# A change to a kernel

A Trainium2 kernel in raw Bass. Each change is traced through the code before it is run; then its result is given, and at the end why.

## The inputs

From the reference program:

~~~python
kernel_name = 'mk_vit_tower_d2_tok_img768_r4_d709d2'
~~~

The reference program's inputs, by name, type and shape:

~~~text
x: float32 [64, 3, 64, 64]
L0_tok_gamma: float32 [3840]
L0_tok_beta: float32 [3840]
L0_tok_W: float32 [3840, 192]
L0_tok_b: float32 [192]
L0_attn_qkv_w: float32 [576, 192]
L0_attn_qkv_b: float32 [576]
L0_attn_out_w: float32 [192, 192]
L0_attn_out_b: float32 [192]
L0_ffn_router_w: float32 [192, 8]
L0_ffn_router_b: float32 [8]
L0_ffn_w1: float32 [8, 192, 288]
L0_ffn_b1: float32 [8, 288]
L0_ffn_w2: float32 [8, 288, 192]
L0_ffn_b2: float32 [8, 192]
L1_attn_ln1_w: float32 [192]
L1_attn_ln1_b: float32 [192]
L1_attn_ln2_w: float32 [192]
L1_attn_ln2_b: float32 [192]
L1_attn_decay: float32 [192]
L1_attn_first: float32 [192]
L1_attn_Wk_a: float32 [192, 192]
L1_attn_Wv_a: float32 [192, 192]
L1_attn_Wr_a: float32 [192, 192]
L1_attn_Wo_a: float32 [192, 192]
L1_attn_Wk_f: float32 [768, 192]
L1_attn_Wv_f: float32 [192, 768]
L1_attn_Wr_f: float32 [192, 192]
L1_ffn_Wg: float32 [8, 192]
L1_ffn_bg: float32 [8]
L1_ffn_Wqkv: float32 [576, 192]
L1_ffn_bqkv: float32 [576]
L1_ffn_Wproj: float32 [192, 192]
L1_ffn_bproj: float32 [192]
L1_ffn_A: float32 [8, 16, 192]
L1_ffn_ba: float32 [8, 16]
L1_ffn_Bm: float32 [8, 576, 16]
L1_ffn_bb: float32 [8, 576]
~~~

## The kernel

This version passes the check below. Parts that the changes do not touch are left out, as marked.

~~~python
import math
from contextlib import ExitStack
import numpy as np
from concourse import mybir
F32 = mybir.dt.float32
F16 = mybir.dt.float16
ALU = mybir.AluOpType
ACT = mybir.ActivationFunctionType
AX = mybir.AxisListType.X
P = 128
C = 192
CB = C - P
SEQ = 16
NT = 8
TOK = NT * P
HALF = TOK // 2
SH = HALF // SEQ
HD = 16
HA, HB = P // HD, CB // HD
NH = HA + HB
E = 8
HID = 288
NCH = E * HID // P
KF = 768
PIX = 768
FEAT = 960
PDIM = 3840
WS = 16.0
EPS = 1e-5
BIG = 1e38
GROUPS = ((294, 5), (294, 5), (168, 4), (12, 3), (192, 1))
K_ID = 0
K_HM = K_ID + P
K_HMB = K_HM + HA
K_AM = K_HMB + HB
K_BNW = K_AM + SEQ
K_TRI = K_BNW + 30
K_N = K_TRI + E * E
C_QB0, C_B1, C_LN1WA, C_LN1WB, C_LN1BA, C_LN1BB, C_LN2WA, C_LN2WB, C_LN2BA, C_LN2BB, C_DECA, C_DECB, \
    C_FIRA, C_FIRB, C_BA, C_QB1 = 0, 5, 23, 24, 25, 26, 27, 28, 29, 30, 31, 32, 33, 34, 35, 36
C_N = 41
R_OUT, R_RT, R_PJ, R_GT, R_N = 0, C, C + E, 2 * C + E, 2 * C + 2 * E
LATE = {}
_at = 0
for _name, _width in (("kvr", 3 * C), ("wo", C), ("kf", KF), ("wr", C), ("gate", E), ("la", P),
                      ("qkv1", 3 * C), ("proj", C)):
    LATE[_name] = _at
    _at += _width
LATE_N = _at
EARLY = {"qkv0": 0, "out0": 3 * C, "router": 4 * C}
EARLY_N = 4 * C + E
FULL_N = 6 * C + 3 * C + 3 * C
# ... lines 53 to 59 stand in the diff
        self.bank, self.before, self.done, self.release = {}, {}, {}, {}
        self.latest, self.count, self.total = {}, {}, 0
    def add(self, name, bank=None, by=None, at=None, counted=True):
        if bank is None:
            bank = self.total % 8
        self.bank[name] = bank
        self.before[name] = self.latest.get(bank)
        self.latest[bank] = name
        if by == "order":
            self.release[name] = None
            return
        by = by or f"bank_free{bank}"
        self.count[by] = at or self.count.get(by, 0) + 1
        self.release[name] = (by, self.count[by])
        if counted:
            self.total += 1
            self.done[name] = self.total
def plan_fills():
    f = Fills()
    def busy(name):
        f.add(("busy", name), by="order")
    def gated(hf):
        busy(("ce", hf))
        f.add(("ce", hf))
        f.add(("la", hf), by="hw_ready", at=2 * hf + 1)
    def norm(phase, pairs=range(4)):
        for pr in pairs:
            if phase.startswith("mix"):
                f.add(("x", phase, pr), by="xf_ready")
            else:
                f.add(("x", phase, pr), by="x_ready", at=4 * PHASES.index(phase) + pr + 1)
    for t in range(NT + 1):
        if t < NT:
            f.add(("tokT", t, 0))
            f.add(("tokT", t, 1), by="tokx_ready")
        if t == 0:
            f.add("beta")
        if t:
            f.add(("tok", t - 1))
        if t in (4, 6, 8):
            norm("attn0", (t // 2 - 2,))
    def attention(a):
        for step, hf in ATTENTION_ORDER:
            if a == 0 and (step, hf) == ("st", 0):
                norm("attn0", (3,))
                busy("st")
            if a == 1 and (step, hf) == ("values1", 0):
                gated(1)
            if a == 1 and (step, hf) == ("st", 0):
                norm("attn1", (2, 3))
            if a == 1 and (step, hf) == ("values0", 0):
                f.add(("router1", 1))
            if a == 0 and (step, hf) == ("pj", 1):
                norm("moe", (0, 1))
            if (step, hf) in (("pt", 1), ("pj", 1)) or a == 1 and step == "qkv":
                busy((step, a, hf))
            if step == "qkv":
                for s in SLOTS:
                    f.add(("qkv", a, hf, s[0]), by="qkv_ready")
            elif step in ("values0", "values1"):
                for g in range(4):
                    f.add(("va", a, hf, int(step[-1]), g), by="v_dve_ready" if g % 2 == 0 else "v_act_ready")
                f.add(("vb", a, hf, int(step[-1])), by="v_act_ready")
            else:
                for i in range(4 if step in ("st", "ot") else 2):
                    f.add((step, a, hf, i), by={"st": "st_ready", "pt": "pt_ready", "ot": "os_ready"}.get(step))
    attention(0)
# ... lines 127 to 133 stand in the diff
                f.add(("x", "moe", 3), bank=7, by="x_ready", at=8)
            if u in LEFT:
                f.add(("hl", LEFT[u]), bank=5 + 2 * (u % 2), by="left_gelu")
                f.add(("g", LEFT[u]), bank=4 + 2 * (u % 2))
        if u:
            for pr in range(2):
                f.add(("y", u - 1, pr), bank=4 + 2 * ((u - 1) % 2) + pr)
            if u in (2, 6):
                f.add(("ct", u // 4), bank=unit_chunks(u)[0][0] % 4, by="ct_ready")
            if u == 3:
                f.add(("router0", 1), bank=unit_chunks(u)[0][0] % 4)
            if u == UNITS - 1:
                for pr in range(2):
                    f.add(("x", "mix1", pr), bank=pr, by="xf_ready")
            if u - 2 in LEFT:
                for pr in range(2):
                    f.add(("z", LEFT[u - 2], pr), bank=4 + 2 * (u % 2) + pr)
    def kvr(*names):
        for name in names:
            f.add(name, by="kvr_ready")
    kvr(("k", 0), ("v", 0))
    busy("mix1")
    norm("mix1", (2, 3))
    busy("k")
    kvr(("k", 1))
    for b in range(3):
        for i in range(2):
            f.add(("gap", b, i), by="gap_read")
        if b == 0:
            kvr(("k", 2))
        for i in range(3):
            f.add(("over", b, i), by="ew_ready")
        if b < 2:
            kvr(("v", b + 1))
    kvr(("r", 0), ("r", 1), ("r", 2))
    for b in range(3):
        f.add(("num", b))
        f.add(("den", b))
    for pr in range(4):
        if pr == 2:
            busy("wo")
        f.add(("wo", pr))
    norm("mix2", (0, 1))
    busy("kf")
    for m in range(6):
        if m == 3:
            norm("mix2", (2, 3))
        f.add(("kf", 0, m), by="relu_ready")
    for pr in range(2):
        f.add(("r", 0, pr), by="tanh_ready")
    for m in range(6):
        f.add(("kf", 1, m), by="relu_ready")
    for pr in range(2):
        f.add(("kv", 0, pr))
    for pr in range(2):
        f.add(("r", 1, pr), by="tanh_ready")
    for pr in range(2):
        f.add(("kv", 1, pr))
    norm("attn1", (0, 1))
    busy("router1")
    f.add(("router1", 0))
    gated(0)
    attention(1)
    return f
ATTENTION_ORDER = (("qkv", 0), ("st", 0), ("values0", 0), ("s", 0), ("values1", 0), ("qkv", 1), ("pt", 0), ("ot", 0),
                   ("st", 1), ("pj", 0), ("values0", 1), ("s", 1), ("values1", 1), ("pt", 1), ("ot", 1), ("pj", 1))
RECURRENCE_ORDER = (("maxima", 0), ("maxima", 1), ("states", 0), ("maxima", 2), ("states", 1), ("sums", 0),
                    ("states", 2), ("sums", 1), ("outputs", 0), ("sums", 2), ("outputs", 1), ("outputs", 2))
KVR_ORDER = (("k", 0), ("v", 0), ("k", 1), ("k", 2), ("v", 1), ("v", 2), ("r", 0), ("r", 1), ("r", 2))
PHASES = ("attn0", "moe", "mix1", "mix2", "attn1")
def build(nc, tok_x, tok_w, tok_wh, tok_g, tok_bt, tok_b, early, moe1, moe2, moe_b2, late, full, cols, rows, consts,
          out):
    f = plan_fills()
    with ExitStack() as ctx:
        def sb(name, shape, dt=F32):
            return ctx.enter_context(nc.sbuf_tensor(name, shape, dt))
        def sem(name):
            return ctx.enter_context(nc.semaphore(name))
        H = sb("H", [P, NT, C])
        K = sb("K", [P, K_N])
        col = sb("col", [P, C_N])
        col16 = sb("col16", [P, C_N])
        rowr = sb("rowr", [1, R_N])
        row2 = sb("row2", [P, R_N], F16)
        ones = sb("ones", [P, P], F16)
        id16 = sb("id16", [P, P], F16)
        negid = sb("negid", [P, P])
        ndec = sb("ndec", [P, 2])
        mhalf = sb("mhalf", [P, 2])
        tokb = sb("tokb", [P, C])
        nbias = sb("nbias", [P, 2])
        stats = sb("stats", [P, 2, 30])
        wstats = sb("wstats", [P, 2, 30])
        mv = sb("mv", [P, NT, 2])
        ve = sb("ve", [P, NT])
        rstd = sb("rstd", [P, NT])
        xn = sb("xn", [P, NT // 2, C])
        X_hi = sb("X_hi", [P, NT, 2, P], F16)
        X_lo = sb("X_lo", [P, NT, P], F16)
        gat = sb("gat", [P, 6, NT, E])
# ... lines 234 to 243 left out
        BW = HALF + 1
        RW = 3 * BW
        R = sb("R", [P, 14 * RW])
        Q = sb("Q", [P, 6144])
        PS = ctx.enter_context(nc.psum_tensor("PS", [P, 8, 512], F32))
        def bank(name):
            return PS[:, f.bank[name], :]
# ... lines 251 to 269 left out
        m1a = R[:, 16384:16384 + M1].bitcast(F16).rearrange("p (l n) -> p l n", l=2)
        m1b = R[:, 16384 + M1:16384 + 2 * M1].bitcast(F16).rearrange("p (l n) -> p l n", l=2)
# ... lines 272 to 287 left out
        ctT = Q[0:E, 4608:5632]
# ... lines 289 to 296 left out
        sy_hi = (sy_ah[:, 0:HALF], sy_bh, sy_ah[:, HALF:TOK])
        sy_lo = (sy_al[:, 0:HALF], sy_bl, sy_al[:, HALF:TOK])
# ... lines 299 to 308 left out
        EV = Q[:, 2048:2048 + 3 * HALF]
# ... lines 310 to 317 left out
        def start(buf, b, shift=0):
            return buf[:, BW * b + shift:BW * b + shift + HALF]
# ... lines 320 to 325 left out
        psum_filled = sem("psum_filled")
# ... lines 327 to 358 left out
        ct_ready = sem("ct_ready")
# ... lines 360 to 386 left out
        readers = {"tokx_ready": tokx_ready, "x_ready": x_ready, "xf_ready": xf_ready, "qkv_ready": qkv_ready,
                   "st_ready": st_ready, "v_dve_ready": v_dve_ready, "v_act_ready": v_act_ready, "pt_ready": pt_ready,
                   "os_ready": os_ready, "ct_ready": ct_ready, "gelu_ready": gelu_ready, "left_gelu": left_gelu,
# ... lines 390 to 393 left out
        for a in range(0, M1, 576):
            moe_pieces.append((raw_m1a[:, a:a + 576], m1a[:, 0, a:a + 576], m1a[:, 1, a:a + 576], WS))
        for a in range(0, M1, 576):
            moe_pieces.append((raw_m1b[:, a:a + 576], m1b[:, 0, a:a + 576], m1b[:, 1, a:a + 576], WS))
# ... lines 398 to 413 left out
        def _(sp):
# ... lines 415 to 440 left out
            sp.wait_ge(psum_filled, f.done["ot", 0, 1, 3])
# ... lines 442 to 448 left out
        def _(pool):
# ... lines 450 to 497 left out
            for i, (raw, hi, lo, _) in enumerate(moe_pieces):
# ... lines 499 to 510 left out
            for i, (raw, hi, lo, _) in enumerate(late_pieces):
# ... lines 512 to 520 left out
            for _ in ("H", "Z"):
# ... lines 522 to 524 left out
            def weighted(b):
                pool.wait_ge(re_ready, 4 * b + 4)
                nc.gpsimd.tensor_tensor(EV[:, HALF * b:HALF * b + HALF], start(E2b, b), start(rV, b),
# ... lines 528 to 546 left out
        def _(act):
            hn = [0]
            def filled(name):
                act.wait_ge(psum_filled, f.done[name])
            def x_high(phase, pairs_=range(4)):
                for pr in pairs_:
                    name = ("x", phase, pr)
                    filled(name)
                    nc.scalar.activation(X_hi[:, 2 * pr:2 * pr + 2],
                                         bank(name).rearrange("p (t k n) -> p t k n", t=2, k=2),
                                         ACT.Copy).then_inc(hi_ready, 1)
# ... lines 558 to 563 left out
            for i in range(3):
                k = 3 + i
                act.wait_ge(tokw_in[k], 16)
                for s_ in range(5):
                    c = 5 * k + s_
                    ins = nc.scalar.activation(scaled[:, i, s_], raw_w[:, k, s_], ACT.Copy, scale=gbt[:, c:c + 1])
# ... lines 570 to 573 left out
            nc.scalar.activation(wf[:, 6], raw_wh[:, 0], ACT.Copy, scale=gbt[:, 30:31]).then_inc(act_step, 1)
            nc.scalar.activation(wf[:, 7], raw_wh[:, 1], ACT.Copy, scale=gbt[:, 31:32]).then_inc(act_step, 1)
            tok_norm(1)
            for t in range(NT):
                for i in range(2):
                    name = ("tokT", t, i)
                    filled(name)
                    if i == 0 and t >= 2:
                        filled(("tok", t - 2))
                    nc.scalar.activation(tx_f[t % 2][:, 4 * i:4 * i + 4, :], bank(name), ACT.Copy).then_inc(
# ... lines 584 to 586 left out
                if t == 0:
                    act.wait_ge(loaded["cols"], 48)
                    nc.scalar.activation(col16[:], col[:], ACT.Copy, scale=WS).then_inc(cols_ready, 1)
                    act.wait_ge(loaded["consts"], 16)
                    nc.scalar.activation(id16[:], K[:, K_ID:K_ID + P], ACT.Copy).then_inc(cols_ready, 1)
                    act.wait_ge(const_ready, 1)
                    for a, b, s_ in ((R_OUT, C, WS * WS), (R_RT, E, WS), (R_PJ, C, WS * WS), (R_GT, E, WS)):
                        nc.scalar.activation(row2[0:1, a:a + b], rowr[:, a:a + b], ACT.Copy,
                                             scale=s_).then_inc(cols_ready, 1)
                if t in (1, 2):
                    act.wait_ge(loaded["early"], 16)
                    w = (early_a, early_b)[t - 1]
                    nc.scalar.activation(w[:, 0, :], raw_early[:, t - 1], ACT.Copy, scale=WS).then_inc(wearly, 1)
                if t in (4, 6):
                    x_high("attn0", (t // 2 - 2,))
            def high_part(raw, hi, lo, scale):
                nc.scalar.activation(hi, raw, ACT.Copy, scale=scale).then_inc(act_step, 1)
                ast[0] += 1
                nc.scalar.activation(raw, raw, ACT.Copy, scale=scale).then_inc(whi, 1)
            ast = [2]
            def x_high_affine(phase, pairs_):
                for pr in pairs_:
                    act.wait_ge(xf_ready, xf[0] + 1)
                    xf[0] += 1
                    nc.scalar.activation(X_hi[:, 2 * pr:2 * pr + 2], xt_f[phase][:, pr], ACT.Copy).then_inc(hi_ready, 1)
                    hn[0] += 1
            xf = [0]
            def attention(a, before, spare=lambda step: None):
                cb = C_QB0 if a == 0 else C_QB1
                def values(hf, hl):
                    for g in (1, 3):
                        name = ("va", a, hf, hl, g)
                        filled(name)
                        nc.scalar.activation(VA[:, hl, 8 * g:8 * g + 8, :],
                                             bank(name).bitcast(F16).rearrange("p (s n) -> p s n", s=8),
                                             ACT.Copy).then_inc(v_act_ready, 1)
                    name = ("vb", a, hf, hl)
                    filled(name)
                    nc.scalar.activation(VB[:, hl], bank(name).bitcast(F16).rearrange("p (s n) -> p s n", s=16),
                                         ACT.Copy).then_inc(v_act_ready, 1)
                for step, hf in ATTENTION_ORDER:
                    if (step, hf) in before:
                        before[step, hf]()
                    if step == "qkv":
                        n0 = 2 * a + hf
                        if n0:
                            act.wait_ge(bd_ready, 3 * n0)
                        for i, (s, o, m) in enumerate(SLOTS):
                            name = ("qkv", a, hf, s)
                            filled(name)
                            nc.scalar.activation(pairs[s][0:m, 0, :], bank(name)[0:m], ACT.Identity,
                                                 bias=col16[0:m, cb + i:cb + i + 1]).then_inc(hi_ready, 1)
                            hn[0] += 1
                    elif step in ("values0", "values1"):
                        values(hf, int(step[-1]))
                    elif step == "s":
                        for pr in range(2):
                            act.wait_ge(smax_ready, 2 * (2 * a + hf) + pr + 1)
                            nc.scalar.activation(SM[:, pr], SM[:, pr], ACT.Exp).then_inc(exp_ready, 1)
                    elif step == "pt":
                        for pr in range(2):
                            name = (step, a, hf, pr)
                            filled(name)
                            nc.scalar.activation(PT[:, 0, pr], bank(name)[:, 0:3 * P].rearrange("p (k n) -> p k n", k=3),
                                                 ACT.Copy).then_inc(hi_ready, 1)
                            hn[0] += 1
                    elif step == "ot":
                        for pr in range(2):
                            act.wait_ge(os_ready, 4 * (2 * a + hf) + 2 * pr + 2)
                            ts = slice(2 * pr, 2 * pr + 2)
                            nc.scalar.activation(O_hi[:, ts, 0], OS[:, ts, 0], ACT.Copy).then_inc(act_step, 1)
                            ast[0] += 1
                            nc.scalar.activation(O_hi[0:CB, ts, 1], OS[0:CB, ts, 1], ACT.Copy).then_inc(hi_ready, 1)
                            hn[0] += 1
                    spare((step, hf))
            x_high("attn0", (2,))
            mp = [0]
            spare_pieces = {("qkv", 0): 3, ("st", 0): 5, ("ot", 0): 1, ("st", 1): 2, ("pt", 1): 2,
                            ("ot", 1): 1}
            def moe_high(step):
                for _ in range(spare_pieces.get(step, 0)):
                    if mp[0] < NM:
                        if mp[0] in (0, N1):
                            act.wait_ge(loaded["moe"], 16 if mp[0] == 0 else 32)
                        high_part(*moe_pieces[mp[0]])
                        mp[0] += 1
            attention(0, {("st", 0): lambda: x_high("attn0", (3,)), ("pj", 1): lambda: x_high("moe", (0, 1))}, moe_high)
            lp = [0]
            def late_high():
                if lp[0] < NL:
                    if lp[0] == 0:
                        act.wait_ge(loaded["late"], 16)
                    if lp[0] == 2 * len(late_cuts):
                        act.wait_ge(loaded["full"], 16)
                    high_part(*late_pieces[lp[0]])
                    lp[0] += 1
            def gate_exp(n, hf):
                act.wait_ge(gmax_ready, n)
                ts = slice(4 * hf, 4 * hf + 4)
# ... lines 686 to 691 stand in the diff
                        act.wait_ge(hp_ready, n - 2)
                    b = col[:, C_B1 + c:C_B1 + c + 1]
# ... lines 694 to 711 stand in the diff
                    if n >= 2:
                        act.wait_ge(left_low, n - 1)
                    c = C_B1 + 2 * E + n % 2
                    nc.scalar.activation(glf[n % 2], bank(("hl", n)), ACT.Gelu, bias=col[:, c:c + 1],
                                         scale=1.0 / WS).then_inc(left_gelu, 1)
                if u - 1 in LEFT:
                    n = LEFT[u - 1]
                    act.wait_ge(bank_free[f.bank["g", n]], f.release["g", n][1])
                    if n >= 2:
                        filled(("z", n - 2, 1))
                    nc.scalar.activation(glh[n % 2], glf[n % 2], ACT.Copy).then_inc(left_high, 1)
                if u > 1:
                    late_high()
                if u == UNITS - 1:
                    x_high_affine("mix1", (0, 1))
            def kvr(*names):
                for name in names:
                    n, block = name
                    dst, fn, sc = {"k": (rK, ACT.Copy, 1 / WS), "v": (rV, ACT.Copy, 1 / WS),
                                   "r": (rT, ACT.Tanh, 0.5 / WS)}[n]
                    filled(name)
                    nc.scalar.activation(start(dst, block), bank(name), fn, scale=sc).then_inc(kvr_ready, 1)
            def decays(b):
                dec = C_DECB if b == 1 else C_DECA
                for i, (e1, e2) in enumerate(((start(E1f, b), start(E2f, b)), (start(E1b, b), start(E2b, b)))):
                    name = ("gap", b, i)
                    filled(name)
                    nc.scalar.activation(e2, bank(name), ACT.Relu, bias=col[:, dec:dec + 1]).then_inc(act_step, 1)
                    ast[0] += 1
                    nc.scalar.activation(e1, bank(name), ACT.Relu, bias=ndec[:, b % 2:b % 2 + 1],
                                         scale=-1.0).then_inc(gap_read, 1)
                    act.wait_ge(act_step, ast[0])
                    nc.scalar.activation(e2, e2, ACT.Exp, scale=-1.0).then_inc(re_ready, 1)
                    act.wait_ge(gap_read, 2 * b + i + 1)
                    nc.scalar.activation(e1, e1, ACT.Exp, scale=-1.0).then_inc(re_ready, 1)
            def weights(b):
                fir = C_FIRB if b == 1 else C_FIRA
                for i, e in enumerate((start(Mf, b), start(Mb, b, 1), start(rK, b))):
                    name = ("over", b, i)
                    filled(name)
                    u = col[:, fir:fir + 1] if i == 2 else 0.0
                    nc.scalar.activation(e, bank(name), ACT.Exp, bias=u).then_inc(ew_ready, 1)
            def sy_high(b):
                act.wait_ge(sy_ready, 2 * b + 1)
                nc.scalar.activation(sy_hi[b], start(E1b, b), ACT.Copy).then_inc(hi_ready, 1)
                hn[0] += 1
            kvr(("k", 0), ("v", 0))
            x_high_affine("mix1", (2, 3))
            kvr(("k", 1))
            for b in range(3):
                decays(b)
                if b == 0:
                    kvr(("k", 2))
                weights(b)
                if b < 2:
                    kvr(("v", b + 1))
            kvr(("r", 0), ("r", 1), ("r", 2))
            for b in range(3):
                sy_high(b)
            x_high_affine("mix2", range(4))
            def ffn_high(hf):
                for m in range(6):
                    n = 6 * hf + m
                    filled(("kf", hf, m))
                    if n >= 2:
                        act.wait_ge(sq_ready, n - 1)
                    nc.scalar.activation(kfr[m % 2], bank(("kf", hf, m)), ACT.Relu, scale=1 / WS).then_inc(relu_ready, 1)
                    act.wait_ge(relu_ready, n + 1)
                    nc.scalar.activation(kfh[hf][:, m], kfr[m % 2], ACT.Square).then_inc(hi_ready, 1)
                    hn[0] += 1
            def receptance(hf):
                for pr in range(2):
                    name = ("r", hf, pr)
                    filled(name)
                    nc.scalar.activation(tr_[:, 2 * hf + pr], bank(name)[:, 0:2 * C], ACT.Tanh,
                                         scale=0.5 / WS).then_inc(tanh_ready, 1)
            ffn_high(0)
            receptance(0)
            ffn_high(1)
            receptance(1)
            def gated(hf):
                sl = slice(HALF * hf, HALF * (hf + 1))
                name = ("ce", hf)
                filled(name)
                nc.scalar.activation(ceF[:, sl], bank(name), ACT.Copy).then_inc(ce_ready, 1)
                nc.scalar.activation(cstack[0:E, sl], bank(name)[0:E], ACT.Copy).then_inc(act_step, 1)
                nc.scalar.activation(cstack[64:64 + E, sl], bank(name)[0:E], ACT.Copy).then_inc(hi_ready, 1)
                ast[0] += 1
                act.wait_ge(hw_ready, 2 * hf + 1)
                nc.scalar.activation(hw_hi[:, sl], hwF, ACT.Copy).then_inc(hi_ready, 1)
# ... lines 802 to 808 left out
        def _(dve):
# ... lines 810 to 817 left out
            def filled(name):
                dve.wait_ge(psum_filled, f.done[name])
# ... lines 820 to 828 left out
            def tok_stats(t):
                dve.wait_ge(x_in[t % 3], 16 * (t // 3 + 1))
                a = 0
                for i, (n, _) in enumerate(GROUPS):
# ... lines 833 to 838 left out
            def tok_out(t):
                name = ("tok", t)
                filled(name)
# ... lines 842 to 873 left out
            def ln_norm(t, src, n, k):
                dve.wait_ge(rstd_ready, n)
                if k >= 4:
                    dve.wait_ge(psum_filled, x_fill(k - 4))
# ... lines 878 to 914 left out
            def x_affine(phase, pairs_):
                wa, wb, ba, bb = {"mix1": (C_LN1WA, C_LN1WB, C_LN1BA, C_LN1BB),
                                  "mix2": (C_LN2WA, C_LN2WB, C_LN2BA, C_LN2BB)}[phase]
                for pr in pairs_:
                    name = ("x", phase, pr)
                    filled(name)
# ... lines 921 to 934 left out
            def attention(a, after_pair):
# ... lines 936 to 950 left out
                def softmax_in(hf, pr):
                    name = ("s", a, hf, pr)
                    filled(name)
# ... lines 954 to 972 left out
                def values(hf, hl):
                    for g in (0, 2):
                        name = ("va", a, hf, hl, g)
                        filled(name)
# ... lines 977 to 980 left out
                def scores_sum(hf):
                    if 2 * a + hf:
                        dve.wait_ge(ot_ready, 2 * (2 * a + hf))
                    for pr in range(2):
                        name = ("st", a, hf, 2 * pr)
                        filled(name)
# ... lines 987 to 989 left out
                        filled(name)
# ... lines 991 to 997 left out
                def outputs_low(hf):
                    for i in range(4):
                        name = ("ot", a, hf, i)
                        filled(name)
# ... lines 1002 to 1010 left out
                def project(hf):
                    for pr in range(2):
                        name = ("pj", a, hf, pr)
                        filled(name)
# ... lines 1015 to 1067 left out
            def gate_logits(name, tiles):
                nt = tiles.stop - tiles.start
                filled(name)
# ... lines 1071 to 1102 left out
            for t in range(NT):
# ... lines 1104 to 1107 left out
                if t == 0:
                    filled("beta")
# ... lines 1110 to 1145 left out
            for u in range(UNITS + 1):
                if u == UNITS:
                    x_affine_low("mix1", (0, 1))
                if u < UNITS:
                    for n, _, slot in unit_chunks(u):
# ... lines 1151 to 1158 left out
                if u:
                    hf, e = divmod(u - 1, E)
                    for pr in range(2):
                        name = ("y", u - 1, pr)
                        filled(name)
# ... lines 1164 to 1170 left out
                    if u - 2 in LEFT:
                        n = LEFT[u - 2]
                        for pr in range(2):
                            name = ("z", n, pr)
                            filled(name)
# ... lines 1176 to 1181 left out
                if u == UNITS:
                    for pr in range(2):
                        released(("y", u - 1, pr))
                if u in LEFT:
                    n = LEFT[u]
                    filled(("g", n))
# ... lines 1188 to 1190 left out
                if u - 1 in LEFT:
                    n = LEFT[u - 1]
                    dve.wait_ge(left_high, n + 1)
                    if n >= 2:
                        filled(("z", n - 2, 1))
# ... lines 1196 to 1211 left out
                if u == UNITS - 1:
# ... lines 1213 to 1221 left out
            def scan(dst, d0, d1, back, op0, op1):
                if back:
                    link(V.tensor_tensor_scan(dst[:, 0:HALF][:, ::-1], d0, d1[:, ::-1], 0.0, op0, op1))
# ... lines 1225 to 1238 left out
            def states(b):
# ... lines 1240 to 1249 left out
                scan(block(Ab, b), e1, EV[:, HALF * b:HALF * b + HALF], 1, ALU.mult, ALU.add)
# ... lines 1251 to 1260 left out
            def outputs(b):
                dve.wait_ge(kvr_ready, KVR_ORDER.index(("r", b)) + 1)
                name = ("num", b)
                filled(name)
# ... lines 1265 to 1268 left out
                filled(name)
# ... lines 1270 to 1277 left out
            def wo_out(t):
                if t % 2 == 0:
                    name = ("wo", t // 2)
                    filled(name)
# ... lines 1282 to 1301 left out
            def ffn_out(hf):
                for pr in range(2):
                    name = ("kv", hf, pr)
                    t = 4 * hf + 2 * pr
                    filled(name)
# ... lines 1307 to 1326 left out
            def gated(hf):
                sl = slice(HALF * hf, HALF * (hf + 1))
# ... lines 1329 to 1333 left out
                filled(name)
# ... lines 1335 to 1346 left out
        def _(pe):
# ... lines 1348 to 1352 left out
            def busy(name, n):
                free(("busy", name))
                for _ in range(n):
# ... lines 1356 to 1370 left out
            def tok_turn(t):
                pe.wait_ge(tokn_ready, t + 1)
                for i in range(2):
# ... lines 1374 to 1378 left out
                    last.then_inc(psum_filled, 1)
            def tok_product(t):
# ... lines 1381 to 1390 left out
                last.then_inc(psum_filled, 1)
            xc = [0]
            def turn(phase, pairs_=range(4)):
                for pr in pairs_:
# ... lines 1395 to 1405 left out
                    last.then_inc(psum_filled, 1)
            def by_rows(o, wa, wb, col0, m, hf, more=()):
                xa, xb = X_hi[:, 4 * hf:4 * hf + 4, 0], X_hi[:, 4 * hf:4 * hf + 4, 1]
                xl = X_lo[:, 4 * hf:4 * hf + 4]
                s = slice(col0, col0 + m)
                mm(o, wa[:, 0, s], xa, True, False)
                mm(o, wa[:, 0, s], xl, False, False)
                mm(o, wa[:, 1, s], xa, False, False)
                mm(o, wb[:, 0, s], xb, False, False)
                for w, x in more:
                    mm(o, w, x, False, False)
                return mm(o, wb[:, 1, s], xb, False, True)
# ... lines 1418 to 1425 left out
            def attention(a, x_pairs, before):
                wa, wb = (early_a, early_b) if a == 0 else (late_a, late_b)
                def qkv(hf):
# ... lines 1429 to 1431 left out
                    for i, (s, o, m) in enumerate(SLOTS):
# ... lines 1433 to 1435 left out
                        if a == 1:
                            pe.wait_ge(hw_ready, 2 * hf + 2)
                            sl = slice(HALF * hf, HALF * (hf + 1))
# ... lines 1439 to 1441 left out
                        by_rows(bank(name)[0:m], wa, wb, c0 + o, m, hf, more).then_inc(psum_filled, 1)
# ... lines 1443 to 1445 left out
                def scores(hf):
# ... lines 1447 to 1451 left out
                    for pr in range(2):
# ... lines 1453 to 1463 left out
                        last.then_inc(psum_filled, 1)
# ... lines 1465 to 1476 left out
                        last.then_inc(psum_filled, 1)
                def values(hf, hl):
                    pe.wait_ge(bd_ready, 3 * (2 * a + hf) + 3)
                    for g in range(4):
# ... lines 1481 to 1485 left out
                        last.then_inc(psum_filled, 1)
# ... lines 1487 to 1494 left out
                    last.then_inc(psum_filled, 1)
                def turn_scores(hf):
                    for pr in range(2):
# ... lines 1498 to 1502 left out
                        last.then_inc(psum_filled, 1)
                def turn_probabilities(hf):
                    for pr in range(2):
# ... lines 1506 to 1511 left out
                        last.then_inc(psum_filled, 1)
                def outputs(hf):
# ... lines 1514 to 1517 left out
                    for pr in range(2):
                        pe.wait_ge(pt_ready, 2 * n0 + pr + 1)
                        oa, ob = [], []
                        for k in range(2):
                            name = ("ot", a, hf, 2 * pr + k)
                            free(name)
                            for o, p in ((oa, 0), (ob, 1)):
                                o.append(bank(name)[:, 2 * P * p:2 * P * (p + 1)].rearrange("p (l n) -> p l n", l=2))
                            for s in range(8):
                                g = 16 * pr + 8 * k + s
                                q, o = columns(s, s, near)
                                ql, ol = columns(s, s, far)
                                mm(oa[k][:, :, o], VA[:, 0, g], PT[:, :, pr, k, q], True, False)
                                mm(oa[k][:, 0, ol], VA[:, 1, g], PT[:, 0, pr, k, ql], False, True)
                        for s in range(8):
                            q, o = columns(s, s, near)
                            ql, ol = columns(s, s, far)
                            i = 8 * pr + s
                            for k, r in ((0, slice(0, CB)), (1, slice(CB, P))):
                                mm(ob[k][0:CB, :, o], VB[r, 0, i], PT[r, :, pr, 2, q], True, False)
                            for k, r in ((0, slice(0, CB)), (1, slice(CB, P))):
                                last = mm(ob[k][0:CB, 0, ol], VB[r, 1, i], PT[r, 0, pr, 2, ql], False, True)
                                if s == 7:
                                    last.then_inc(psum_filled, 1)
                def project(hf):
                    c1 = EARLY["out0"] if a == 0 else LATE["proj"]
                    for pr in range(2):
                        name = ("pj", a, hf, pr)
                        free(name)
                        pe.wait_ge(ot_ready, 2 * (2 * a + hf) + pr + 1)
                        for j in range(2):
                            t = 2 * pr + j
                            last = by_tokens(bank(name)[:, C * j:C * j + C], O_hi[:, t, 0], O_lo[:, t], O_hi[:, t, 1],
                                             wa, wb, slice(c1, c1 + C), R_OUT if a == 0 else R_PJ)
                        last.then_inc(psum_filled, 1)
                for step, hf in ATTENTION_ORDER:
                    if (step, hf) in before:
                        before[step, hf]()
                    if (step, hf) in (("pt", 1), ("pj", 1)):
                        busy((step, a, hf), 7 if a == 0 or step == "pj" else 16)
                    if a == 1 and step == "qkv":
                        busy((step, a, hf), 13 if hf else 8)
                    if step == "qkv":
                        qkv(hf)
                    elif step == "st":
                        scores(hf)
                    elif step in ("values0", "values1"):
                        values(hf, int(step[-1]))
                    elif step == "s":
                        turn_scores(hf)
                    elif step == "pt":
                        turn_probabilities(hf)
                    elif step == "ot":
                        outputs(hf)
                    else:
                        project(hf)
            def router(name, tiles, wa, wb, at, bias):
                free(name)
                for i, t in enumerate(tiles):
                    last = by_tokens(bank(name)[:, E * i:E * i + E], X_hi[:, t, 0], X_lo[:, t], X_hi[:, t, 1],
                                     wa, wb, slice(at, at + E), bias)
                last.then_inc(psum_filled, 1)
            beta((3, 0, 4))
            for t in range(NT + 1):
                if t < NT:
                    tok_turn(t)
                if t == 0:
                    beta((1, 5, 2, 6, 7)).then_inc(psum_filled, 1)
                if t:
                    tok_product(t - 1)
                if t in (4, 6, 8):
                    turn("attn0", (t // 2 - 2,))
            pe.wait_ge(early_low, 2)
            pe.wait_ge(cols_ready, 10)
            def first_scores():
                turn("attn0", (3,))
                busy("st", 20)
            attention(0, 2, {("st", 0): first_scores, ("pj", 1): lambda: turn("moe", (0, 1))})
            pe.wait_ge(x_ready, 6)
            router(("router0", 0), range(0, 4), early_a, early_b, EARLY["router"], R_RT)
# ... lines 1598 to 1606 stand in the diff
                    n = LEFT[u]
                    name = ("hl", n)
                    free(name)
                    by_rows(bank(name), m1a, m1b, P * (2 * E + n % 2), P, n // 2).then_inc(psum_filled, 1)
                    name = ("g", n)
                    free(name)
                    pe.wait_ge(ct_ready, n // 2 + 1)
                    pe.wait_ge(sel_ready, 1)
                    mm(bank(name), sel[:, n % 2], ctT[:, HALF * (n // 2):HALF * (n // 2 + 1)], True,
                       True).then_inc(psum_filled, 1)
                if u:
                    v = u - 1
                    pe.wait_ge(hp_ready, 2 * v + 2)
                    if v == 0:
                        pe.wait_ge(wlo, NM)
                    for pr in range(2):
                        free(("y", v, pr))
                        for j in range(2):
                            o = bank(("y", v, pr))[:, C * j:C * j + C]
                            x = slice(P * (2 * pr + j), P * (2 * pr + j) + P)
                            for n, c, slot in unit_chunks(v):
                                w = slice(C * c, C * c + C)
                                mm(o, hgh[slot][:, x], m2[:, 0, w], j == 0 and n % 2 == 0, False)
                                mm(o, hgl[slot][:, x], m2[:, 0, w], False, False)
                                last = mm(o, hgh[slot][:, x], m2[:, 1, w], False, n % 2 == 1)
                        last.then_inc(psum_filled, 1)
                    if u - 2 in LEFT:
                        n = LEFT[u - 2]
                        pe.wait_ge(left_low, n + 1)
                        w = slice(C * (2 * E + n % 2), C * (2 * E + n % 2) + C)
                        for pr in range(2):
                            name = ("z", n, pr)
                            free(name)
                            for j in range(2):
                                t = 2 * pr + j
                                o = bank(name)[:, C * j:C * j + C]
                                x = slice(P * t, P * t + P)
                                mm(o, glh[n % 2][:, x], m2[:, 0, w], j == 0, False)
                                mm(o, gll[n % 2][:, x], m2[:, 0, w], False, False)
                                last = mm(o, glh[n % 2][:, x], m2[:, 1, w], False, n % 2 == 0)
                            for j in range(2 * (n % 2)):
                                t = 4 * (n // 2) + 2 * pr + j
                                last = mm(bank(name)[:, C * j:C * j + C], ctT[:, P * t:P * t + P], b2s[:], False, True)
                            last.then_inc(psum_filled, 1)
                    if u in (2, 6):
                        hf = u // 4
                        pe.wait_ge(gate_ready, hf + 1)
                        name = ("ct", hf)
                        free(name)
                        for i in range(4):
                            last = T_.transpose(bank(name)[0:E, P * i:P * i + P], gat[:, 4, 4 * hf + i], ident)
                        last.then_inc(psum_filled, 1)
                    if u == 3:
                        pe.wait_ge(x_ready, 8)
                        router(("router0", 1), range(4, NT), early_a, early_b, EARLY["router"], R_RT)
                    if u == UNITS - 1:
                        turn("mix1", (0, 1))
            pe.wait_ge(wlo, NM + 2)
            def kvr(*names):
                for name in names:
                    n, block = name
                    c0 = LATE["kvr"] + C * "kvr".index(n)
                    free(name)
                    if block == 1:
                        for hf in range(2):
                            last = by_rows(bank(name)[64 * hf:64 * hf + 64], late_a, late_b, c0 + P, CB, hf)
                    else:
                        last = by_rows(bank(name), late_a, late_b, c0, P, block // 2)
                    last.then_inc(psum_filled, 1)
            pe.wait_ge(x_ready, 10)
            kvr(("k", 0), ("v", 0))
            busy("mix1", 14)
            turn("mix1", (2, 3))
            busy("k", 8)
            pe.wait_ge(x_ready, 12)
            kvr(("k", 1))
            def added(name, *terms):
                free(name)
                for i, (w, x) in enumerate(terms):
                    last = mm(bank(name), w, x, i == 0, i == len(terms) - 1)
                last.then_inc(psum_filled, 1)
# ... lines 1688 to 1709 left out
            for pr in range(4):
# ... lines 1711 to 1730 left out
                last.then_inc(psum_filled, 1)
            def ffn_keys(hf):
                for m in range(6):
# ... lines 1734 to 1737 left out
                    by_rows(bank(name), late_a, late_b, LATE["kf"] + P * m, P, hf).then_inc(psum_filled, 1)
            def receptance(hf):
                for pr in range(2):
# ... lines 1741 to 1746 left out
                    last.then_inc(psum_filled, 1)
            def ffn_values(hf):
                for pr in range(2):
# ... lines 1750 to 1761 left out
                    last.then_inc(psum_filled, 1)
# ... lines 1763 to 1772 left out
            def gated(hf):
# ... lines 1774 to 1779 left out
                last.then_inc(psum_filled, 1)
                name = ("la", hf)
                free(name)
                by_rows(bank(name), late_a, late_b, LATE["la"], P, hf).then_inc(psum_filled, 1)
# ... lines 1784 to 1810 left out
def _constants():
# ... lines 1812 to 1818 left out
    k[:, K_BNW:K_BNW + 30] = [x for _, w in GROUPS for x in (w, 1, w) * 2]
# ... lines 1820 to 1894 left out
~~~

## The check

Each version is built for the chip and then run in the instruction-level simulator with its race detector on. The run must end, and the outputs must be finite and agree with the reference within bounds. A version can fail by a data race, a semaphore race, a deadlock, NaN or inf, wrong values, a read of memory that it has not written, or a refusal by the build. The simulator fills memory that was never written with NaN and refuses most reads of bytes that still belong to an earlier tile.

## Change 1, to the kernel above

~~~diff
--- before.py
+++ after.py
@@ -53,7 +53,9 @@
 SLOTS = (("QA", 0, P), ("KA", P, P), ("VA", 2 * P, P), ("KVB", 3 * P, P), ("QB", 4 * P, CB))
 UNITS = 2 * E
 def unit_chunks(u):
-    return [(2 * u + i, 2 * (u % E) + i, (2 * u + i) % 4) for i in range(2)]
+    return [(2 * u + i, 2 * (u % E) + i, (2 * u + i) % 6) for i in range(2)]
+def ahead(u):
+    return [c for v in ((0, 1) if u == 0 else (u + 1,)) if v < UNITS for c in unit_chunks(v)]
 LEFT = {4: 0, 7: 1, 10: 2, 13: 3}
 class Fills:
     def __init__(self):
@@ -127,7 +129,7 @@
     f.add(("router0", 0), bank=4)
     for u in range(UNITS + 1):
         if u < UNITS:
-            for n, _, _ in unit_chunks(u):
+            for n, _, _ in ahead(u):
                 f.add(("h", n), bank=n % 4, by="gelu_ready")
             if u == 0:
                 f.add(("x", "moe", 2), bank=6, by="x_ready", at=7)
@@ -686,6 +688,12 @@
                 nc.scalar.activation(gat[:, 1, ts], gat[:, 1, ts], ACT.Exp).then_inc(exp_ready, 1)
             gate_exp(1, 0)
             for u in range(UNITS):
+                if u in (3, 7):
+                    hf = u // 4
+                    name = ("ct", hf)
+                    filled(name)
+                    nc.scalar.activation(ctT[:, HALF * hf:HALF * (hf + 1)], bank(name)[0:E],
+                                         ACT.Copy).then_inc(ct_ready, 1)
                 for n, c, slot in unit_chunks(u):
                     filled(("h", n))
                     if n >= 3:
@@ -694,18 +702,12 @@
                     nc.scalar.activation(ge[n % 3], bank(("h", n)), ACT.Gelu, bias=b,
                                          scale=1.0 / WS).then_inc(act_step, 1)
                     ast[0] += 1
-                    if u >= 2:
-                        filled(("y", u - 2, 1))
+                    if u >= 3:
+                        filled(("y", u - 3, 1))
                     nc.scalar.activation(hgh[slot], bank(("h", n)), ACT.Gelu, bias=b,
                                          scale=1.0 / WS).then_inc(gelu_ready, 1)
                 if u == 0:
                     x_high("moe", (2, 3))
-                if u in (3, 7):
-                    hf = u // 4
-                    name = ("ct", hf)
-                    filled(name)
-                    nc.scalar.activation(ctT[:, HALF * hf:HALF * (hf + 1)], bank(name)[0:E],
-                                         ACT.Copy).then_inc(ct_ready, 1)
                 if u in LEFT:
                     n = LEFT[u]
                     filled(("hl", n))
@@ -1598,9 +1600,9 @@
             pe.wait_ge(wlo, N1)
             for u in range(UNITS + 1):
                 if u < UNITS:
-                    for n, c, _ in unit_chunks(u):
+                    for n, c, _ in ahead(u):
                         free(("h", n))
-                        by_rows(bank(("h", n)), m1a, m1b, P * c, P, u // E).then_inc(psum_filled, 1)
+                        by_rows(bank(("h", n)), m1a, m1b, P * c, P, n // (2 * E)).then_inc(psum_filled, 1)
                 if u == 0:
                     turn("moe", (2, 3))
                 if u in LEFT:
~~~

### Trace

1. Hunks in order.
- `unit_chunks`: the slot index for `hgh`/`hgl` goes from `% 4` to `% 6`. `ahead(u)` is new: units 0 and 1 at u=0, otherwise unit u+1, and nothing at u=15.
- `plan_fills`: the `("h", n)` fills follow `ahead(u)`. Banks stay `n % 4`, released by `gelu_ready`.
- ACT: the `ct` copy (PSUM to `ctT`, increment of `ct_ready`) moves from after the chunks of u=3 and u=7 to before them.
- ACT: the guard on `hgh[slot]` goes from y of u-2 to y of u-3.
- PE: the h matmuls follow `ahead(u)`, and the half is `n // (2 * E)`.

2. Slots. Unit u writes slots 2u%6 and 2u%6+1, and unit 3 reuses 0 and 1 from unit 0. The guard `if u >= 3: filled(("y", u - 3, 1))` names that last reader. Does `hgh` have six entries? The declarations of `hgh` and `hgl` are among the left-out lines, as are the DVE lines that write `hgl` (1151 to 1158), so the printed lines do not decide this. The `ge[n % 3]` ring still has its `hp_ready, n - 2` wait.

3. The half index. For n=0..15, `n // 16` is 0; for n=16..31 it is 1. Unit 8 starts at n=16, now issued at u=7, and `c = 2*(u%8)+i` comes with the tuple. The values match the old `u // E`. The x tiles 4..7 were turned at u=0 (`turn("moe", (2, 3))`), long before u=7. PE's wait `x_ready` 8 for them stands at u=3.

4. Bank reuse under `ahead`. At u=0, h0..h3 take banks 0..3. At u=1, h4 and h5 take banks 0 and 1, with before = h0 and h1, so PE needs `gelu_ready` 1 and 2. ACT supplies those in unit 0 with no y guard. At u=2, h6 and h7 take banks 2 and 3 after h2 and h3, which are ACT unit 1. The gelu order stays ascending in n, so `count["gelu_ready"]` still gives n+1. At u=15 nothing is added, and `x mix1` in banks 0 and 1 follows h28 and h29, as before.

5. ct 0. Its bank is `unit_chunks(2)[0][0] % 4` = 4%4 = 0. With `ahead`, h4 was filled at u=1, so ct 0 waits for the gelu of h4 (ACT unit 2). Then at PE u=3, h8 (bank 0) waits for `ct_ready` 1. ACT makes that at the head of u=3, before h6, and no cycle forms: ct 0 is issued at PE u=2, ahead of h8.

6. router0 half 1. Bank 6%4 = 2, before = h6, gelu in ACT unit 3. At PE u=4, h10 waits for its release by DVE, and only after that comes y 3. Does DVE release it before waiting on y 3? The call to `gate_logits` is left out, so that stays open.

7. The count a reader waits on. `filled(name)` is `psum_filled >= f.done[name]`, and `done` is the position in the plan, so the plan's order must match PE's issue order, or some other wait must cover the gap. For u=6 the plan prints: h14, h15; then y(5,0), y(5,1); then `if u in (2, 6): f.add(("ct", u // 4)...)`; and only then `if u - 2 in LEFT:` z. Since 6-2=4 is in `LEFT`, z(0,0) and z(0,1) are planned after ct 1.

8. PE at u=6, in printed order: h14, h15, y(5,0), y(5,1), then `if u - 2 in LEFT:` z(0,0), z(0,1), each with `last.then_inc(psum_filled, 1)`, and only then `if u in (2, 6):` the four transposes of ct 1. With y(5,1) at count N, the plan gives ct 1 done = N+1, z(0,0) = N+2, z(0,1) = N+3. The machine increments z(0,0) at N+1, z(0,1) at N+2, ct 1 at N+3. So `filled(("ct", 1))` is met by z(0,0), before the transposes are issued. At u=2 no z exists, and ct 0 is exact.

9. How did the earlier version survive this mismatch? There ACT at u=7 first ran `filled(("h", 14))` and `filled(("h", 15))`. Those fills were issued at PE u=7, after ct 1, and the plan put them after all of N+1..N+3, so the h14 wait needed count N+4 and implied ct 1. The ct copy came after those chunks. The wait covering ct 1 was therefore the one on h14.

10. In the changed code two things remove that cover. h14 and h15 are filled at PE u=6, before y 5, so their counts lie below N+1. And the ct copy now stands ahead of the chunk loop of u=7. What else on ACT could wait past N+2 beforehand? Unit 6 waits for h12 and h13, `hp_ready` up to 11, and y(3,1). u=6 is not in `LEFT`, nor is 5. `late_high()` waits for loads only. None of these implies ct 1.

11. The effect. Once z(0,0) completes, ACT may run `nc.scalar.activation(ctT[:, 512:1024], bank(name)[0:E], ...)` on bank 0 while PE still has z(0,1) to do, waits `gate_ready` 2, and then transposes into bank 0, partitions 0 to 7. PE's own `free(("ct", 1))` waits for the gelu of h12 only, so it does not hold off the ACT read. Read and write are unordered. The Trainium skill's PSUM page says a TensorE write and a ScalarE read on one bank and quadrant must be kept apart by a semaphore, or they collide. ACT runs ahead here: its unit 6 needs only h12 and h13 (PE u=5) and y 3, so it is likely to be already waiting when z(0,0) lands. It would then copy leftover h12 data into `ctT` for tokens 512 on.

12. The same mismatch at u=15 (`x mix1` planned before z 3, issued after it) is read by DVE. DVE's printed block waits `filled(("z", 3, pr))` at u=15 before the `UNITS - 1` section, and count z(3,1) in the plan equals the last of the four increments. That one is untouched.

13. Ranking. The unseen points (length of `hgh`, DVE placement of the second gate) could fail earlier but have no printed line against them. The ct 1 read rests wholly on printed lines and does not depend on timing: no wait orders ACT's read of bank 0 after PE's transposes. Wrong values would follow from it, but the race detector should name the access first. All increments involved come from PE in order, so this is an unordered access rather than a semaphore race. The forecast is a data race on PSUM bank 0.

Verdict before the run: it fails with a data race (chance of passing: 5 in 100).

### Result

The version failed with a data race.

~~~text
PsumBankConflict: PSUM bank conflict (core 0): Activation READ(PS) and the earlier PE WRITE(PS) both use PSUM bank 0, partitions 0-31, and nothing orders them: the earlier instruction is PE instruction #1430 and engine Activation is only synchronized with PE instructions through #1420.
Prior Instruction I-4240 :  PE Matmult out=[dt.float32@PS_set+384:[[4096, 8], [1, 128]]] in=[dt.float32@K_set:[[250, 128], [1, 128]], dt.float32@gat_set+312:[[384, 128], [1, 8]]] start_tensor_calc=True stop_tensor_calc=True is_transpose=True tile_size=(128, 32) tile_position=(0, 0)  update:S[psum_filled]++1
Current Instruction I-673 : ACT Activation wait:S[psum_filled]>=125 out=[dt.float32@Q_set+5120:[[6144, 8], [1, 512]]] in=[dt.float32@PS_set:[[4096, 8], [1, 512]], 0, 1, 0] func=ActivationFunctionType.Copy  update:S[ct_ready]++1
~~~

## Trying a fix

Steps 7 to 11 found this. ACT's wait for 125 is met by PE #1420, the end of z(0,0); six matmuls of z(0,1) and four transposes follow, the last being #1430 at `PS_set+384`. The plan must number z before ct 1, which also mends `x mix1` at u=15.

~~~diff
--- before.py
+++ after.py
@@ -141,4 +141,7 @@
             for pr in range(2):
                 f.add(("y", u - 1, pr), bank=4 + 2 * ((u - 1) % 2) + pr)
+            if u - 2 in LEFT:
+                for pr in range(2):
+                    f.add(("z", LEFT[u - 2], pr), bank=4 + 2 * (u % 2) + pr)
             if u in (2, 6):
                 f.add(("ct", u // 4), bank=unit_chunks(u)[0][0] % 4, by="ct_ready")
@@ -148,7 +151,4 @@
                 for pr in range(2):
                     f.add(("x", "mix1", pr), bank=pr, by="xf_ready")
-            if u - 2 in LEFT:
-                for pr in range(2):
-                    f.add(("z", LEFT[u - 2], pr), bank=4 + 2 * (u % 2) + pr)
     def kvr(*names):
         for name in names:
~~~

ACT's wait becomes 127, the increment of the last ct 1 transpose. The z fills use banks 4 to 7 and the moved ones banks 0 to 3, so predecessors, release counts and the total stay. PE had already passed `gate_ready` 2 without ACT's unit 7, so the longer wait should not deadlock. The remaining risk is a later fault in left-out lines, such as a guard on the six slots or on reused buffers; passing is likelier than not. Chance of passing: 77 in 100.

The patched version passed the check.

The run confirms that planning z before ct 1 closes the conflict and that nothing else fails the check; the patched version was not run on a chip. It cures the fault, giving up no part of the change. The forecast's "the moved ones banks 0 to 3" is false: the moved z fills take banks 4 to 7, and ct, `router0` 1 and `x mix1` take banks 0 to 2. No run tested `x mix1` alone.

## Why change 1 failed

The rule comes from the code: `filled(name)` waits for `f.done[name]`, a position in the plan, so the planned number of a fill that is read must be no lower than its place in PE's real order of increments, or another wait, made before the read, must order the read after the fill. Before the change, `filled(("h", 14))` was that wait.

A chip is exposed too (not run): the Trainium skill's PSUM page reports an error and mostly wrong reads for a TensorE write against a ScalarE read in one bank and quadrant, and an earlier read would take stale data.

The trace in hindsight. Steps 8 to 10 decided it: the count of ct 1 that lies two too low, the h14 wait that used to cover it, and the loss of that cover. They hold on recounting. Step 11's remark that ACT would likely be waiting already when z(0,0) lands was a guess; the message lists the PE write as earlier, so stale h12 data was not shown. That step's claim that ACT's unit 6 needs only h12, h13 and y 3 is false: it leaves out the waits on `hp_ready`, up to 11, which step 10 lists. Steps 2 and 6 left open the length of `hgh` and DVE's placement of the second gate; the patched version keeps six slots and that router order, which settles both for the check. Step 12's second misorder, `x mix1` before z 3, was harmless in the passing kernel, which has it too, and the patch removes it as well.

To carry over. When fills are issued earlier, or a reader is moved ahead of other waits on one counting semaphore, compare the planned count of each fill with PE's real issue order, since a wait for a later count may have been hiding an existing mismatch.
